# A change to a kernel

A Trainium2 kernel in raw Bass. Each change is traced through the code before it is run; then its result is given, and at the end why.

## The inputs

The reference program's inputs, by name, type and shape:

~~~text
x: float32 [50000, 128]
src: int32 [25000]
dst: int32 [25000]
edge_attr_96: float32 [25000, 96]
L0_gnn_W1: float32 [128, 128]
L0_gnn_b1: float32 [128]
L0_gnn_g1: float32 [128]
L0_gnn_be1: float32 [128]
L0_gnn_W2: float32 [128, 128]
L0_gnn_b2: float32 [128]
L0_gnn_g2: float32 [128]
L0_gnn_be2: float32 [128]
L0_gnn_Wo: float32 [128, 128]
L0_gnn_bo: float32 [128]
L1_gnn_u: float32 [64, 64]
L1_gnn_W1: float32 [288, 256]
L1_gnn_b1: float32 [256]
L1_gnn_gamma: float32 [256]
L1_gnn_beta: float32 [256]
L1_gnn_W2: float32 [256, 128]
L1_gnn_b2: float32 [128]
~~~

## The kernel

This version passes the check below. Parts that the changes do not touch are left out, as marked.

~~~python
import concourse.bass as bass
from concourse import mybir
from contextlib import ExitStack
def wait(eng, sem, value):
    if isinstance(value, int) and value <= 0:
        return
    eng.wait_ge(sem, value)
NB = 4
def unit(n, nb=NB):
    return n, n % nb, n // nb + 1
def shift(t, d, nb=NB):
    n, b, f = t
    return n + d, (b + d) % nb, f + (b + d) // nb
def pipeline(eng, total, body, nb=NB):
    loops = total // nb
    for n in range(nb):
        body(unit(n, nb))
    with eng.Fori(1, loops - 1) as i:
        for b in range(nb):
            body((i * nb + b, b, i + 1))
    for n in range((loops - 1) * nb, total):
        body(unit(n, nb))
def staged(total, stage, t, d, nb=NB):
    n = t[0]
    if not isinstance(n, int) or 0 <= n + d < total:
# ... lines 26 to 32 stand in the diff
    N, D = x.shape
    E, DE = ea.shape
    H = V1.shape[1]
    DU = u.shape[1]
    EPS = 1e-5
    TG = 4
    GE = TG * P
    GROUPS = -(-E // GE)
    EP = GROUPS * GE
    TILES = GROUPS * TG
    TQ = TILES // 2
    SKIP = 60000
    FILL_A, FILL_R = 23, 17
    NT = P * FILL_R * FILL_A
    assert N <= 1 << 16 and EP < 1 << 20
    assert NT >= N and E < EP and TILES % 2 == 0
    YW = D + DE
    BR = 5
    BLK = P * BR
    BLOCKS = N // BLK
    REST = N - BLOCKS * BLK
    UNITS = BLOCKS + 1
    assert 0 < REST <= P
    src_s = nc.dram_tensor("src_sorted", [EP], i32).ap()
    dst_s = nc.dram_tensor("dst_sorted", [EP + 2], i32).ap()
    deg_s = nc.dram_tensor("degree_by_slot", [EP], f32).ap()
    NO_EDGE = EP
    x1_slot = nc.dram_tensor("x1_by_slot", [EP + 1, D], f32).ap()
    ye_tab = nc.dram_tensor("y_e_by_node", [NT, YW], f32).ap()
    def bc(a, p, n):
        return a.rearrange("p (o d) -> p o d", o=1).to_broadcast([p, n, a.shape[1]])
    ctx = ExitStack()
    with ctx:
        def sb(name, shape, dt=f32):
            return ctx.enter_context(nc.sbuf_tensor(name, shape, dt))
        def sem(name):
            return ctx.enter_context(nc.semaphore(name))
        def sems(name, nb=NB):
            return [sem(f"{name}{b}") for b in range(nb)]
        ident = sb("ident", [P, P])
        ones = sb("ones", [P, 1])
        w1 = sb("w1", [P, D])
        w2 = sb("w2", [P, D])
        wo = sb("wo", [P, D])
        b1_row = sb("b1_row", [1, D])
        g1_bc = sb("g1_bc", [P, D])
        be1_bc = sb("be1_bc", [P, D])
        b2_row = sb("b2_row", [1, D])
        bo_bc = sb("bo_bc", [P, D])
        c2_bc = sb("c2_bc", [P, D])
        g2_col = sb("g2_col", [P, 1])
        be2_col = sb("be2_col", [P, 1])
        vx = sb("vx", [P, H])
        ve = sb("ve", [DE, H])
        vu = sb("vu", [DU, H])
        v2 = sb("v2", [P, 2, D])
        u_col = sb("u_col", [DU, 1])
        c1_col = sb("c1_col", [P, 2])
        gamma_col = sb("gamma_col", [P, 2])
        beta_col = sb("beta_col", [P, 2])
        src_idx = sb("src_idx", [P, TILES], i32)
        src_col = sb("src_col", [P, TILES])
        src_neg = sb("src_neg", [P, TILES])
        x1_idx = sb("x1_idx", [P, TILES], i32)
        put_idx = sb("put_idx", [P, TILES], i32)
        dst_col = sb("dst_col", [P, TILES], i32)
        rdeg = sb("rdeg", [P, TILES])
        de2 = sb("de2", [P, TILES])
# ... lines 101 to 105 left out
        fill_ye = fills.enter_context(nc.sbuf_tensor("fill_ye", [P, FILL_R, YW], f32))
        deg = fills.enter_context(nc.sbuf_tensor("deg", [TQ, 2 * P], f32))
        x1c = fills.enter_context(nc.sbuf_tensor("x1c", [P, D], f32))
        tile_dst = fills.enter_context(nc.sbuf_tensor("tile_dst", [TQ, 2, P + 1], i32))
        diff_hi = fills.enter_context(nc.sbuf_tensor("diff_hi", [TQ, 2, P + 1], bf16))
        diff_lo = fills.enter_context(nc.sbuf_tensor("diff_lo", [TQ, 2, P + 1], bf16))
        with ExitStack() as st:
            def tb(name, shape, dt=f32):
                return st.enter_context(nc.sbuf_tensor(name, shape, dt))
            def ps(name):
                return st.enter_context(nc.psum_tensor(name, [P, 512], f32))
            pad_src = tb("pad_src", [1, EP - E], i32)
            pad_dst = tb("pad_dst", [1, EP - E + 1], i32)
            pad_front = tb("pad_front", [1, 1], i32)
            src_t = tb("src_t", [TQ, 2 * P], i32)
            dst_t = tb("dst_t", [TQ, 2 * P], i32)
            nxt_t = tb("nxt_t", [TQ, 2 * P], i32)
# ... lines 123 to 126 left out
            prv_t = tb("prv_t", [TQ, 2 * P], i32)
            before_t = tb("before_t", [TQ, 2, P], i32)
            diff = tb("diff", [TQ, 2, P])
            pos = tb("pos", [TQ, 2 * P], i32)
# ... lines 131 to 174 left out
            weights = [
# ... lines 176 to 178 left out
                (vx[:, :], V1[0:D, :]), (ve[:, :], V1[D:D + DE, :]), (vu[:, :], V1[D + DE:, :]),
# ... lines 180 to 185 left out
            with nc.Block() as block:
# ... lines 187 to 260 left out
                def _(dve):
                    done = [0]
                    def step(ins):
                        done[0] += 1
                        ins.then_inc(v_step, 1)
                        dve.wait_ge(v_step, done[0])
                    def running_max(bufs, width):
                        k, d = 0, 1
                        while d < width:
                            dve.tensor_copy(bufs[1 - k][:, 0:d], bufs[k][:, 0:d])
                            step(dve.tensor_tensor(bufs[1 - k][:, d:width], bufs[k][:, d:width],
# ... lines 272 to 275 left out
                    step(dve.tensor_scalar(x1c[:, :], be1_bc[:, :], 0.0, None, ALU.max))
                    dve.sem_inc(c_x1, 1)
                    step(dve.bn_stats(st6[:, :], x1c[:, :]))
                    step(dve.bn_aggr(mv[:, :], st6[:, :]))
# ... lines 280 to 283 left out
                    step(dve.reciprocal(rs[:, :], rs[:, :]))
                    dve.tensor_scalar(x2n[:, :], x1c[:, :], mv[:, 0:1], rs[:, :], ALU.subtract,
                                      ALU.mult).then_inc(c_norm, 1)
                    dve.wait_ge(c_y, 1)
                    step(dve.tensor_tensor(yc[:, :], ps_y[:, 0:D], bo_bc[:, :], ALU.add))
# ... lines 289 to 292 left out
                    step(dve.tensor_tensor(same[:, :], dst_t[:, :], nxt_t[:, :], ALU.is_equal))
# ... lines 294 to 302 left out
                    step(dve.tensor_tensor(diff[:, :, :], tile_dst[:, :, 0:P], before_t[:, :, :],
                                           ALU.subtract))
                    dve.memset(diff_lo[:, :, P:P + 1], 0.0)
                    dve.memset(diff_hi[:, :, P:P + 1], float(P))
                    step(dve.tensor_copy(diff_hi[:, :, 0:P], diff[:, :, :]))
                    dve.tensor_tensor(diff_lo[:, :, 0:P], diff[:, :, :], diff_hi[:, :, 0:P], ALU.subtract)
                    dve.wait_ge(pos_ok, 1)
                    step(dve.tensor_tensor(same[:, :], dst_t[:, :], prv_t[:, :], ALU.is_equal))
                    step(dve.tensor_tensor(first[1][:, :], same[:, :], pos[:, :], ALU.mult))
                    step(dve.tensor_tensor(first[0][:, :], pos[:, :], first[1][:, :], ALU.subtract))
# ... lines 313 to 317 left out
                    step(dve.tensor_copy(firstT[0][:, 1:TQ], ps_t[0:1, P:P + TQ - 1]))
# ... lines 319 to 322 left out
                    step(dve.tensor_copy(first_in[:, :], ps_t[0:TQ, 2 * P:2 * P + 1]))
                    step(dve.tensor_scalar(first[1][:, :], first[0][:, :], first_in[:, :], -1.0, ALU.max,
# ... lines 325 to 330 left out
                    step(last)
# ... lines 332 to 381 left out
        with ExitStack() as st:
            def tb(name, shape, dt=f32):
                return [st.enter_context(nc.sbuf_tensor(f"{name}_a{b}", shape, dt)) for b in range(NB)]
            def ps(name):
                return [st.enter_context(nc.psum_tensor(f"{name}_a{b}", [P, 512], f32)) for b in range(2)]
            idx = tb("idx", [P, TG], i32)
            xg = tb("xg", [P, TG, D])
            drow = tb("drow", [P, GE + 1], i32)
            srow = tb("srow", [TQ, GE], i32)
# ... lines 391 to 409 left out
            psV = [st.enter_context(nc.psum_tensor(f"psV_a{b}", [P, 1024], f32)) for b in range(2)]
# ... lines 411 to 437 left out
            with nc.Block() as block:
                @block.sync
                def _(sp):
# ... lines 441 to 461 left out
                    def body(t):
                        staged(GROUPS, rows, t, 3)
                        staged(GROUPS, more_rows, t, 3)
                        fill(*t)
                        staged(GROUPS, store, t, -3)
# ... lines 467 to 478 left out
                def _(pool):
# ... lines 480 to 490 left out
                    def body(t):
                        staged(GROUPS, get, t, 3)
                        staged(GROUPS, affine, t, -3)
# ... lines 494 to 499 left out
                def _(pe):
# ... lines 501 to 528 left out
                    def body(t):
                        staged(GROUPS, sums, t, 1)
# ... lines 531 to 535 left out
                def _(act):
# ... lines 537 to 558 left out
                    def body(t):
                        staged(GROUPS, relu, t, -3)
                        staged(GROUPS, root, t, -1)
                        staged(GROUPS, norm, t, -1)
# ... lines 563 to 569 left out
                def _(dve):
# ... lines 571 to 632 left out
                    def body(t):
                        chain(*t)
                        staged(GROUPS, moments, t, -1)
                        staged(GROUPS, match_up, t, 2)
                        staged(GROUPS, compare, t, 1)
                        staged(GROUPS, rstd, t, -1)
                        staged(GROUPS, find, t, -1)
# ... lines 640 to 647 left out
        with ExitStack() as st:
            def tb(name, shape, dt=f32):
                return [st.enter_context(nc.sbuf_tensor(f"{name}_b{b}", shape, dt)) for b in range(NB)]
            def ps(name, n=1):
                return [st.enter_context(nc.psum_tensor(f"{name}_b{b}", [P, 512], f32)) for b in range(n)]
            idx = tb("idx", [P, TG], i32)
            pidx = tb("pidx", [P, TG], i32)
            xg = tb("xg", [P, TG, D])
            eg = tb("eg", [P, TG, DE])
            x1r = tb("x1r", [P, TG, D])
            drow = tb("drow", [P, GE + 1], i32)
# ... lines 659 to 662 left out
            eT = tb("eT", [DE, TG, P])
# ... lines 664 to 672 left out
            psA, psE = ps("psA", 2), ps("psE", 2)
            psZ, psT, psX, psY = ps("psZ")[0], ps("psT")[0], ps("psX")[0], ps("psY")[0]
# ... lines 675 to 683 left out
            eT_done = sem("b_edge_sums_with_carry")
# ... lines 685 to 702 left out
            with nc.Block() as block:
                @block.sync
                def _(sp):
# ... lines 706 to 725 left out
                    pipeline(sp, GROUPS, lambda t: staged(GROUPS, loads, t, 3))
                @block.gpsimd
                def _(pool):
# ... lines 729 to 732 left out
                    def body(t):
                        staged(GROUPS, get, t, 3)
                        staged(GROUPS, save, t, -3)
# ... lines 736 to 744 left out
                def _(pe):
                    def sums(n, b, f):
# ... lines 747 to 750 left out
                        wait(pe, eT_done, TG * (n - 1))
                        for j in range(TG):
                            pe.matmul(psA[b % 2][:, j * P:(j + 1) * P], xg[b][:, j, :], S[b][:, j, :],
                                      start=True, stop=True)
                            last = pe.matmul(psE[b % 2][0:DE, j * P:(j + 1) * P], eg[b][:, j, :], S[b][:, j, :],
                                             start=True, stop=True)
                        last.then_inc(summed, 1)
                    def product(n, b, f):
# ... lines 759 to 767 left out
                        pe.wait_ge(eT_done, TG * (n + 1))
                        wait(pe, ye_e, n)
                        for j in range(TG):
                            last = pe.transpose(psT[:, j * DE:(j + 1) * DE], eT[b][:, j, :], ident[0:DE, 0:DE])
# ... lines 772 to 785 left out
                    def body(t):
                        staged(GROUPS, turn, t, -2)
                        staged(GROUPS, sums, t, 1)
                        staged(GROUPS, outp, t, -2)
# ... lines 790 to 796 left out
                def _(act):
# ... lines 798 to 808 left out
                    def edge_mean(n, b, f):
                        wait(act, put[b], 64 * (f - 1))
                        act.wait_ge(et_done, n + 1)
                        for j in range(TG):
                            last = act.activation(ye[b][:, j, D:YW], psT[:, j * DE:(j + 1) * DE], ACT.Copy,
# ... lines 814 to 818 left out
                    def body(t):
                        staged(GROUPS, relu, t, -2)
                        staged(GROUPS, edge_mean, t, -1)
                        staged(GROUPS, root, t, -1)
                        staged(GROUPS, norm, t, -1)
# ... lines 824 to 830 left out
                def _(dve):
                    dve.memset(aT[NB - 1][:, TG - 1, :], 0.0)
                    dve.memset(eT[NB - 1][:, TG - 1, :], 0.0).then_inc(primed, 1)
                    dve.wait_ge(primed, 1)
                    def match_up(n, b, f):
                        matches(dve, drow, row_in, S, Q, summed, [aT_done, eT_done], match, n, b, f)
                    def chain(n, b, f):
                        dve.wait_ge(match, n + 1)
                        dve.wait_ge(summed, n + 1)
                        wait(dve, z_done, n - NB + 1)
                        wait(dve, et_done, n - NB + 1)
                        a = carry(dve, aT, Q, psA[b % 2], aT_done, P, n, b)
                        e = carry(dve, eT, Q, psE[b % 2], eT_done, DE, n, b)
                        for j in range(TG):
                            a(j)
                            e(j)
                    def moments(n, b, f):
                        dve.wait_ge(more_in[b], 48 * f + (16 if is_last(n) else 0))
                        dve.wait_ge(z_done, n + 1)
                        wait(dve, n_done, n - NB + 1)
                        for j in range(TG):
                            last = dve.scalar_tensor_tensor(
                                v[b][:, j, :], psZ[:, j * D:(j + 1) * D], rdeg[:, bass.ds(n * TG + j, 1)],
                                x1r[b][:, j, :], ALU.mult, ALU.add)
                        last.then_inc(v_done, 1)
                        dve.wait_ge(v_done, n + 1)
                        for j in range(TG):
                            last = dve.bn_stats(st6[b][:, j, :], v[b][:, j, :])
                        last.then_inc(small, 1)
                        dve.wait_ge(small, 3 * n + 1)
                        hold(dve)
                        for j in range(TG):
                            last = dve.bn_aggr(mv[b][:, j, :], st6[b][:, j, :])
                        last.then_inc(small, 1)
                        dve.wait_ge(small, 3 * n + 2)
                        dve.tensor_scalar(var[b][:, :], mv[b][:, :, 1], EPS, None, ALU.add).then_inc(small, 1)
                    def rows_y(n, b, f):
                        dve.wait_ge(y_done, n + 1)
                        wait(dve, put[b], 64 * (f - 1))
                        dve.tensor_tensor(ye[b][:, :, 0:D], psY[:, :].rearrange("p (t d) -> p t d", d=D),
                                          bc(bo_bc[:, :], P, TG), ALU.add).then_inc(ye_y, 1)
                    def rstd(n, b, f):
                        dve.wait_ge(std_done, n + 1)
                        dve.reciprocal(r[b][:, :], var[b][:, :]).then_inc(r1_done, 1)
                        dve.wait_ge(r1_done, n + 1)
                        dve.scalar_tensor_tensor(nmr[b][:, :], mv[b][:, :, 0], -1.0, r[b][:, :], ALU.mult,
                                                 ALU.mult).then_inc(r_done, 1)
                    def body(t):
                        chain(*t)
                        staged(GROUPS, moments, t, -1)
                        staged(GROUPS, rows_y, t, -2)
                        staged(GROUPS, rstd, t, -1)
                        staged(GROUPS, match_up, t, 2)
                    match_up(*unit(0))
                    match_up(*unit(1))
                    pipeline(dve, GROUPS, body)
                    moments(*unit(GROUPS - 1))
                    rstd(*unit(GROUPS - 1))
                    rows_y(*unit(GROUPS - 2))
                    rows_y(*unit(GROUPS - 1))
        fills.close()
        FW = YW + 1
        def size(n):
            return (REST, 1) if isinstance(n, int) and n == BLOCKS else (P, BR)
        def rows_of(t, n, c):
            pr, rr = size(n)
# ... lines 897 to 902 stand in the diff
        h0_s = sb("h0_s", [P, UNITS * BR])
        CB = 6
        with ExitStack() as st:
            def tb(name, shape, dt=f32):
                return [st.enter_context(nc.sbuf_tensor(f"{name}_c{b}", shape, dt)) for b in range(CB)]
            def t1(name, shape):
                return st.enter_context(nc.sbuf_tensor(name, shape, f32))
            xb = tb("xb", [P, BR, D])
            F = tb("F", [P, BR, FW])
            st6 = tb("st6", [P, BR, 6])
            mv = tb("mv", [P, BR, 2])
            var = tb("var", [P, BR])
            psG = st.enter_context(nc.psum_tensor("psG", [P, 512], f32))
            psH = st.enter_context(nc.psum_tensor("psH", [P, 512], f32))
            blk_in = sems("c_block_loaded", CB)
            ones_set = sem("c_ones_set")
            s_done = sem("c_sum_ready")
            small = sem("c_small_steps")
            std_done = sem("c_std_ready")
            r1_done = sem("c_rstd_ready")
            r_done = sem("c_rstd_and_shift_ready")
            n_done = sem("c_h0_ready")
            m_done = sem("c_moments_added")
            with nc.Block() as block:
                @block.sync
                def _(sp):
                    def load(n, b, f):
                        pr, rr = size(n)
                        wait(sp, m_done, n - CB + 1)
                        hold(sp)
                        sp.dma_start(xb[b][0:pr, 0:rr, :], rows_of(x, n, D)).then_inc(blk_in[b], 16)
                        sp.dma_start(F[b][0:pr, 0:rr, 0:YW], rows_of(ye_tab, n, YW)).then_inc(blk_in[b], 16)
                    pipeline(sp, UNITS, lambda t: load(*t), CB)
                @block.vector
                def _(dve):
                    for b in range(CB):
                        last = dve.memset(F[b][:, :, YW:FW], 1.0)
                    last.then_inc(ones_set, 1)
                    def moments(n, b, f):
                        pr, rr = size(n)
                        dve.wait_ge(blk_in[b], 32 * f)
                        y = F[b][0:pr, 0:rr, 0:D]
                        dve.scalar_tensor_tensor(y, xb[b][0:pr, 0:rr, :], 2.0, y, ALU.mult,
                                                 ALU.add).then_inc(s_done, 1)
                        dve.wait_ge(s_done, n + 1)
                        for j in range(rr):
                            last = dve.bn_stats(st6[b][0:pr, j, :], F[b][0:pr, j, 0:D])
                        last.then_inc(small, 1)
                        dve.wait_ge(small, 3 * n + 1)
                        hold(dve)
                        for j in range(rr):
                            last = dve.bn_aggr(mv[b][0:pr, j, :], st6[b][0:pr, j, :])
                        last.then_inc(small, 1)
                        dve.wait_ge(small, 3 * n + 2)
                        dve.tensor_scalar(var[b][0:pr, 0:rr], mv[b][0:pr, 0:rr, 1], EPS, None,
                                          ALU.add).then_inc(small, 1)
                    def rstd(n, b, f):
                        pr, rr = size(n)
                        r = h0_r[0:pr, bass.ds(n * BR, rr)]
                        dve.wait_ge(std_done, n + 1)
                        dve.reciprocal(r, var[b][0:pr, 0:rr]).then_inc(r1_done, 1)
                        dve.wait_ge(r1_done, n + 1)
                        dve.scalar_tensor_tensor(h0_s[0:pr, bass.ds(n * BR, rr)], mv[b][0:pr, 0:rr, 0], -1.0,
                                                 r, ALU.mult, ALU.mult).then_inc(r_done, 1)
                    def body(t):
                        moments(*t)
                        staged(UNITS, rstd, t, -1, CB)
                    pipeline(dve, UNITS, body, CB)
                    rstd(*unit(UNITS - 1, CB))
                @block.scalar
                def _(act):
                    def root(n, b, f):
                        pr, rr = size(n)
                        act.wait_ge(small, 3 * n + 3)
                        act.activation(var[b][0:pr, 0:rr], var[b][0:pr, 0:rr], ACT.Sqrt).then_inc(std_done, 1)
                    def norm(n, b, f):
                        pr, rr = size(n)
                        act.wait_ge(r_done, n + 1)
                        for j in range(rr):
                            h0 = F[b][0:pr, j, 0:D]
                            last = act.activation(h0, h0, ACT.Identity, bias=h0_s[0:pr, bass.ds(n * BR + j, 1)],
                                                  scale=h0_r[0:pr, bass.ds(n * BR + j, 1)])
                        last.then_inc(n_done, 1)
                    def body(t):
                        root(*t)
                        staged(UNITS, norm, t, -1, CB)
                    pipeline(act, UNITS, body, CB)
                    norm(*unit(UNITS - 1, CB))
                @block.tensor
                def _(pe):
                    pe.wait_ge(ones_set, 1)
                    def gram(n, b, f):
                        pr, rr = size(n)
                        pe.wait_ge(n_done, n + 1)
                        for j in range(rr):
                            first = isinstance(n, int) and n == 0 and j == 0
                            end = isinstance(n, int) and n == BLOCKS
                            pe.matmul(psG[:, 0:FW], F[b][0:pr, j, 0:D], F[b][0:pr, j, :], start=first, stop=end)
                            last = pe.matmul(psH[0:DE, 0:DE + 1], F[b][0:pr, j, D:YW], F[b][0:pr, j, D:FW],
                                             start=first, stop=end)
                        last.then_inc(m_done, 1)
                    pipeline(pe, UNITS, lambda t: gram(*t), CB)
                @block.gpsimd
                def _(pool):
                    pool.wait_ge(m_done, UNITS)
            gex = t1("gex", [DE, P])
            vgx = t1("vgx", [P, H])
            vge = t1("vge", [DE, H])
            cc = t1("cc", [P, 2])
            mq = t1("mq", [P, 6])
            mu = t1("mu", [P, 2])
            bvar = t1("bvar", [P, 2])
            psT = st.enter_context(nc.psum_tensor("psT_bn", [P, 512], f32))
            psX = st.enter_context(nc.psum_tensor("psX_bn", [P, 512], f32))
            psE = st.enter_context(nc.psum_tensor("psE_bn", [P, 512], f32))
            psM = st.enter_context(nc.psum_tensor("psM_bn", [P, 512], f32))
            vs = sem("n_vector_steps")
            t_done = sem("n_cross_moments_transposed")
            vg_done = sem("n_moment_products")
            pr_done = sem("n_weighted")
            q_done = sem("n_sums_ready")
            std_done = sem("n_std_ready")
            with nc.Block() as block:
                @block.tensor
# ... lines 1027 to 1033 stand in the diff
                    pe.matmul(psE[0:DE, 0:H], ge[:, 0:DE], ve[:, :], start=False, stop=True).then_inc(vg_done, 1)
                    pe.wait_ge(pr_done, 1)
                    for k in range(2):
                        hk = slice(k * P, (k + 1) * P)
                        pe.matmul(psM[:, k:k + 1], vgx[:, hk], ones[:, :], start=True, stop=False)
                        pe.matmul(psM[:, k:k + 1], vge[:, hk], ones[0:DE, :], start=False, stop=True)
                        pe.matmul(psM[:, 2 + k:3 + k], vx[:, hk], gx[:, YW:FW], start=True, stop=False)
                        pe.matmul(psM[:, 2 + k:3 + k], ve[:, hk], ge[:, DE:DE + 1], start=False, stop=True)
                        last = pe.matmul(psM[:, 4 + k:5 + k], vu[:, hk], u_col[:, :], start=True, stop=True)
# ... lines 1043 to 1049 stand in the diff
                    count = [0]
                    def step(ins):
                        count[0] += 1
                        ins.then_inc(vs, 1)
# ... lines 1054 to 1059 stand in the diff
                    dve.tensor_tensor(vgx[:, :], psX[:, 0:H], vx[:, :], ALU.mult)
                    dve.tensor_tensor(vge[:, :], psE[0:DE, 0:H], ve[:, :], ALU.mult).then_inc(pr_done, 1)
                    dve.wait_ge(q_done, 1)
                    step(dve.tensor_copy(mq[:, :], psM[:, 0:6]))
                    step(dve.tensor_tensor(bvar[:, :], mq[:, 2:4], mq[:, 2:4], ALU.mult))
                    step(dve.tensor_tensor(bvar[:, :], mq[:, 0:2], bvar[:, :], ALU.subtract))
                    step(dve.tensor_scalar(bvar[:, :], bvar[:, :], EPS, None, ALU.add))
                    step(dve.tensor_tensor(cc[:, :], mq[:, 4:6], c1_col[:, :], ALU.add))
                    step(dve.tensor_tensor(mu[:, :], mq[:, 2:4], cc[:, :], ALU.add))
                    step(dve.tensor_tensor(cc[:, :], cc[:, :], mu[:, :], ALU.subtract))
                    dve.wait_ge(std_done, 1)
                    step(dve.reciprocal(bvar[:, :], bvar[:, :]))
                    step(dve.tensor_tensor(bn_scale[:, :], bvar[:, :], gamma_col[:, :], ALU.mult))
# ... lines 1073 to 1085 stand in the diff
            st6 = tb("st6", [P, BR, 6])
            mv = tb("mv", [P, BR, 2])
            var = tb("var", [P, BR])
            r = tb("r", [P, BR])
            nmr = tb("nmr", [P, BR])
            psT = st.enter_context(nc.psum_tensor("psT_d", [P, 1024], f32))
            psE = st.enter_context(nc.psum_tensor("psE_d", [P, 1024], f32))
            psH = [st.enter_context(nc.psum_tensor(f"psH_d{k}", [P, 512], f32)) for k in range(2)]
            psO = st.enter_context(nc.psum_tensor("psO_d", [P, 1024], f32))
            blk_in = sems("d_block_loaded")
            s_done = sem("d_sum_ready")
# ... lines 1097 to 1104 stand in the diff
            v_done = sem("d_residual_added")
            small = sem("d_small_steps")
            std_done = sem("d_std_ready")
            r1_done = sem("d_rstd_ready")
            r_done = sem("d_rstd_and_shift_ready")
            n_done = sem("d_out_ready")
            stored = sems("d_out_stored")
            def products(n):
                pr, rr = size(n)
                parts = 2 if rr > 1 else 1
                w = pr * rr // parts
                return [(q, q % 2, slice(q // 2 * w, (q // 2 + 1) * w), w) for q in range(2 * parts)]
            with nc.Block() as block:
                @block.sync
                def _(sp):
                    def load(n, b, f):
                        pr, rr = size(n)
                        wait(sp, s_done, n - NB + 1)
                        wait(sp, tr_done, n - NB + 1)
                        wait(sp, hb_done, n - NB + 1)
                        hold(sp)
                        sp.dma_start(xb[b][0:pr, 0:rr, :], rows_of(x, n, D)).then_inc(blk_in[b], 16)
                        sp.dma_start(F[b][0:pr, 0:rr, :], rows_of(ye_tab, n, YW)).then_inc(blk_in[b], 16)
                    pipeline(sp, UNITS, lambda t: load(*t))
                @block.gpsimd
                def _(pool):
                    def plus_b2(n, b, f):
                        pr, rr = size(n)
                        pool.wait_ge(h0_done, n + 1)
                        wait(pool, v_done, n - NB + 1)
                        pool.tensor_tensor(hb[b][0:pr, 0:rr, :], F[b][0:pr, 0:rr, 0:D], bc(c2_bc[0:pr, :], pr, rr),
                                           ALU.add).then_inc(hb_done, 1)
                    pipeline(pool, UNITS, lambda t: plus_b2(*t))
                @block.tensor
                def _(pe):
# ... lines 1140 to 1161 stand in the diff
                        wait(pe, v_done, n)
                        for j in range(rr):
                            for k in range(2):
                                last = pe.matmul(psO[0:pr, j * D:(j + 1) * D], aH[b % 2][:, k, j * P:j * P + pr],
# ... lines 1166 to 1173 stand in the diff
                @block.scalar
                def _(act):
                    def relu(n, b, f, some):
                        wait(act, o_done, n - 1)
                        for q, k, cols, w in products(n)[some]:
                            act.wait_ge(h_done, 4 * n + q + 1)
                            act.activation(aH[b % 2][:, k, cols], psH[k][:, 0:w], ACT.Relu,
                                           bias=bn_shift[:, k:k + 1], scale=bn_scale[:, k:k + 1]
                                           ).then_inc(a_done, 1)
                    def root(n, b, f):
# ... lines 1184 to 1195 stand in the diff
                        act.wait_ge(r_done, n + 1)
                        for j in range(rr):
                            last = act.activation(o[b][0:pr, j, :], v[b][0:pr, j, :], ACT.Identity,
                                                  bias=nmr[b][0:pr, j:j + 1], scale=r[b][0:pr, j:j + 1])
                        last.then_inc(n_done, 1)
                        act.wait_ge(n_done, n + 1)
                        act.dma_start(rows_of(out, n, D), o[b][0:pr, 0:rr, :]).then_inc(stored[b], 16)
                    def body(t):
# ... lines 1204 to 1212 stand in the diff
                    for b in range(NB):
                        act.wait_ge(stored[b], 16 * ((UNITS - 1 - b) // NB + 1))
                @block.vector
                def _(dve):
                    def prepare(n, b, f):
                        pr, rr = size(n)
                        dve.wait_ge(blk_in[b], 32 * f)
                        y = F[b][0:pr, 0:rr, 0:D]
                        dve.scalar_tensor_tensor(y, xb[b][0:pr, 0:rr, :], 2.0, y, ALU.mult,
                                                 ALU.add).then_inc(s_done, 1)
                        dve.wait_ge(s_done, n + 1)
                        for j in range(rr):
                            h0 = F[b][0:pr, j, 0:D]
# ... lines 1226 to 1236 stand in the diff
                        dve.wait_ge(hb_done, n + 1)
                        wait(dve, n_done, n - NB + 1)
                        dve.tensor_tensor(v[b][0:pr, 0:rr, :],
                                          psO[0:pr, 0:rr * D].rearrange("p (r d) -> p r d", d=D),
                                          hb[b][0:pr, 0:rr, :], ALU.add).then_inc(v_done, 1)
                        dve.wait_ge(v_done, n + 1)
                        for j in range(rr):
                            last = dve.bn_stats(st6[b][0:pr, j, :], v[b][0:pr, j, :])
                        last.then_inc(small, 1)
                        dve.wait_ge(small, 3 * n + 1)
                        hold(dve)
                        for j in range(rr):
                            last = dve.bn_aggr(mv[b][0:pr, j, :], st6[b][0:pr, j, :])
                        last.then_inc(small, 1)
                        dve.wait_ge(small, 3 * n + 2)
                        dve.tensor_scalar(var[b][0:pr, 0:rr], mv[b][0:pr, 0:rr, 1], EPS, None,
                                          ALU.add).then_inc(small, 1)
                    def rstd(n, b, f):
                        pr, rr = size(n)
                        dve.wait_ge(std_done, n + 1)
                        dve.reciprocal(r[b][0:pr, 0:rr], var[b][0:pr, 0:rr]).then_inc(r1_done, 1)
                        dve.wait_ge(r1_done, n + 1)
                        dve.scalar_tensor_tensor(nmr[b][0:pr, 0:rr], mv[b][0:pr, 0:rr, 0], -1.0,
                                                 r[b][0:pr, 0:rr], ALU.mult, ALU.mult).then_inc(r_done, 1)
                    def body(t):
# ... lines 1262 to 1271 stand in the diff
_NAMES = ['x', 'src', 'dst', 'edge_attr_96', 'L0_gnn_W1', 'L0_gnn_b1', 'L0_gnn_g1', 'L0_gnn_be1', 'L0_gnn_W2',
          'L0_gnn_b2', 'L0_gnn_g2', 'L0_gnn_be2', 'L0_gnn_Wo', 'L0_gnn_bo', 'L1_gnn_u', 'L1_gnn_W1', 'L1_gnn_b1',
          'L1_gnn_gamma', 'L1_gnn_beta', 'L1_gnn_W2', 'L1_gnn_b2']
def kernel(**inputs):
    import numpy as _np
    import concourse.bacc as _bacc
    from concourse import mybir as _mybir
    from concourse.bass_utils import run_bass_kernel_spmd as _run
    nc = _bacc.Bacc("TRN2", target_bir_lowering=False, num_devices=1)
    arrays, args = {}, []
    for name in _NAMES:
        a = _np.ascontiguousarray(inputs[name])
        arrays[f"in_{name}"] = a
        args.append(nc.dram_tensor(f"in_{name}", a.shape, _mybir.dt.from_np(a.dtype), kind="ExternalInput").ap())
    shape = arrays["in_x"].shape
    args.append(nc.dram_tensor("out_0", shape, _mybir.dt.float32, kind="ExternalOutput").ap())
    build_gnn(nc, *args)
    r = _run(nc, [arrays], core_ids=[0])
    return r.results[0]["out_0"]
~~~

## The check

Each version is built for the chip and then run in the instruction-level simulator with its race detector on. The run must end, and the outputs must be finite and agree with the reference within bounds. A version can fail by a data race, a semaphore race, a deadlock, NaN or inf, wrong values, a read of memory that it has not written, or a refusal by the build. The simulator fills memory that was never written with NaN and refuses most reads of bytes that still belong to an earlier tile.

## Change 1, to the kernel above

~~~diff
--- before.py
+++ after.py
@@ -26,7 +26,7 @@
         stage(*shift(t, d, nb))
 def build_gnn(nc, x, src, dst, ea, W1, b1, g1, be1, W2, b2, g2, be2, Wo, bo,
               u, V1, c1, gamma, beta, V2, c2, out):
-    f32, i32, bf16 = mybir.dt.float32, mybir.dt.int32, mybir.dt.bfloat16
+    f32, i32, bf16, f32r = mybir.dt.float32, mybir.dt.int32, mybir.dt.bfloat16, mybir.dt.float32r
     ALU = mybir.AluOpType
     ACT = mybir.ActivationFunctionType
     P = 128
@@ -897,6 +897,8 @@
             return t[bass.ds(n * BLK, pr * rr), 0:c].rearrange("(p r) c -> p r c", r=rr)
         gx = sb("gx", [P, FW])
         ge = sb("ge", [DE, DE + 1])
+        vx_hi, vx_lo = sb("vx_hi", [P, H], f32r), sb("vx_lo", [P, H], f32r)
+        ve_hi, ve_lo = sb("ve_hi", [DE, H], f32r), sb("ve_lo", [DE, H], f32r)
         bn_scale = sb("bn_scale", [P, 2])
         bn_shift = sb("bn_shift", [P, 2])
         h0_r = sb("h0_r", [P, UNITS * BR])
@@ -1027,7 +1029,7 @@
                 def _(pe):
                     pe.wait_ge(vs, 2)
                     pe.transpose(psT[0:DE, 0:P], gx[:, D:YW], ident[:, :]).then_inc(t_done, 1)
-                    pe.wait_ge(vs, 3)
+                    pe.wait_ge(vs, 7)
                     pe.matmul(psX[:, 0:H], gx[:, 0:D], vx[:, :], start=True, stop=False)
                     pe.matmul(psX[:, 0:H], gex[:, :], ve[:, :], start=False, stop=True)
                     pe.matmul(psE[0:DE, 0:H], gx[:, D:YW], vx[:, :], start=True, stop=False)
@@ -1043,7 +1045,7 @@
                     last.then_inc(q_done, 1)
                 @block.scalar
                 def _(act):
-                    act.wait_ge(vs, 7)
+                    act.wait_ge(vs, 11)
                     act.activation(bvar[:, :], bvar[:, :], ACT.Sqrt).then_inc(std_done, 1)
                 @block.vector
                 def _(dve):
@@ -1054,6 +1056,9 @@
                         dve.wait_ge(vs, count[0])
                     step(dve.tensor_scalar(gx[:, :], psG[:, 0:FW], 1.0 / N, None, ALU.mult))
                     step(dve.tensor_scalar(ge[:, :], psH[0:DE, 0:DE + 1], 1.0 / N, None, ALU.mult))
+                    for w, hi, lo in ((vx, vx_hi, vx_lo), (ve, ve_hi, ve_lo)):
+                        step(dve.tensor_copy(hi[:, :], w[:, :]))
+                        step(dve.tensor_tensor(lo[:, :], w[:, :], hi[:, :].bitcast(f32), ALU.subtract))
                     dve.wait_ge(t_done, 1)
                     step(dve.tensor_copy(gex[:, :], psT[0:DE, 0:P]))
                     dve.wait_ge(vg_done, 1)
@@ -1073,13 +1078,13 @@
                     step(dve.tensor_tensor(bn_shift[:, :], bn_scale[:, :], cc[:, :], ALU.mult))
                     step(dve.tensor_tensor(bn_shift[:, :], bn_shift[:, :], beta_col[:, :], ALU.add))
         with ExitStack() as st:
-            def tb(name, shape, n=NB):
-                return [st.enter_context(nc.sbuf_tensor(f"{name}_d{b}", shape, f32)) for b in range(n)]
+            def tb(name, shape, n=NB, dt=f32):
+                return [st.enter_context(nc.sbuf_tensor(f"{name}_d{b}", shape, dt)) for b in range(n)]
             xb = tb("xb", [P, BR, D])
             F = tb("F", [P, BR, YW])
             hb = tb("hb", [P, BR, D])
-            hT = tb("hT", [P, BLK], 2)
-            eT = tb("eT", [DE, BLK], 2)
+            hT_hi, hT_lo = tb("hT_hi", [P, BLK], 2, f32r), tb("hT_lo", [P, BLK], 2, f32r)
+            eT_hi, eT_lo = tb("eT_hi", [DE, BLK], 2, f32r), tb("eT_lo", [DE, BLK], 2, f32r)
             aH = tb("aH", [P, 2, BLK], 2)
             v = tb("v", [P, BR, D])
             o = tb("o", [P, BR, D])
@@ -1097,8 +1102,10 @@
             h0_done = sem("d_h0_ready")
             hb_done = sem("d_h0_plus_b2")
             tr_done = sem("d_transposed")
-            hT_done = sem("d_h0T_copied")
-            eT_done = sem("d_eT_copied")
+            hi_h = sem("d_h0T_upper_ready")
+            hi_e = sem("d_eT_upper_ready")
+            lo_h = sem("d_h0T_lower_ready")
+            lo_e = sem("d_eT_lower_ready")
             h_done = sem("d_hidden_product")
             a_done = sem("d_hidden_relu")
             o_done = sem("d_output_product")
@@ -1140,22 +1147,26 @@
                     def turn(n, b, f):
                         pr, rr = size(n)
                         pe.wait_ge(h0_done, n + 1)
-                        wait(pe, hT_done, n)
-                        wait(pe, eT_done, n)
+                        wait(pe, lo_h, n)
+                        wait(pe, lo_e, n)
                         for j in range(rr):
                             pe.transpose(psT[:, j * P:j * P + pr], F[b][0:pr, j, 0:D], ident[0:pr, 0:pr])
                             last = pe.transpose(psE[0:DE, j * P:j * P + pr], F[b][0:pr, j, D:YW],
                                                 ident[0:pr, 0:pr])
                         last.then_inc(tr_done, 1)
-                    def hidden(n, b, f):
-                        pe.wait_ge(hT_done, n + 1)
-                        pe.wait_ge(eT_done, n + 1)
-                        for q, k, cols, w in products(n):
+                    def hidden(n, b, f, some):
+                        pe.wait_ge(lo_h, n + 1)
+                        pe.wait_ge(lo_e, n + 1)
+                        for q, k, cols, w in products(n)[some]:
                             wait(pe, a_done, 4 * n + q - 1)
-                            pe.matmul(psH[k][:, 0:w], vx[:, k * P:(k + 1) * P], hT[b % 2][:, cols],
-                                      start=True, stop=False)
-                            pe.matmul(psH[k][:, 0:w], ve[:, k * P:(k + 1) * P], eT[b % 2][:, cols],
-                                      start=False, stop=True).then_inc(h_done, 1)
+                            half = slice(k * P, (k + 1) * P)
+                            pe.matmul(psH[k][:, 0:w], vx_hi[:, half], hT_hi[b % 2][:, cols], start=True, stop=False)
+                            pe.matmul(psH[k][:, 0:w], vx_hi[:, half], hT_lo[b % 2][:, cols], start=False, stop=False)
+                            pe.matmul(psH[k][:, 0:w], vx_lo[:, half], hT_hi[b % 2][:, cols], start=False, stop=False)
+                            pe.matmul(psH[k][:, 0:w], ve_hi[:, half], eT_hi[b % 2][:, cols], start=False, stop=False)
+                            pe.matmul(psH[k][:, 0:w], ve_hi[:, half], eT_lo[b % 2][:, cols], start=False, stop=False)
+                            pe.matmul(psH[k][:, 0:w], ve_lo[:, half], eT_hi[b % 2][:, cols], start=False,
+                                      stop=True).then_inc(h_done, 1)
                     def outp(n, b, f):
                         pr, rr = size(n)
                         pe.wait_ge(a_done, 4 * n + len(products(n)))
@@ -1166,8 +1177,9 @@
                                                  v2[:, k, :], start=(k == 0), stop=(k == 1))
                         last.then_inc(o_done, 1)
                     def body(t):
-                        hidden(*t)
+                        hidden(*t, slice(0, 2))
                         staged(UNITS, turn, t, 1)
+                        hidden(*t, slice(2, 4))
                         outp(*t)
                     turn(*unit(0))
                     pipeline(pe, UNITS, body)
@@ -1184,12 +1196,13 @@
                         pr, rr = size(n)
                         act.wait_ge(small, 3 * n + 3)
                         act.activation(var[b][0:pr, 0:rr], var[b][0:pr, 0:rr], ACT.Sqrt).then_inc(std_done, 1)
-                    def edges(n, b, f):
+                    def upper(n, b, f):
                         pr, rr = size(n)
                         act.wait_ge(tr_done, n + 1)
                         wait(act, h_done, 4 * (n - 1))
-                        act.activation(eT[b % 2][:, 0:pr * rr], psE[0:DE, 0:pr * rr], ACT.Copy
-                                       ).then_inc(eT_done, 1)
+                        act.activation(hT_hi[b % 2][:, 0:pr * rr], psT[:, 0:pr * rr], ACT.Copy).then_inc(hi_h, 1)
+                        act.activation(eT_hi[b % 2][:, 0:pr * rr], psE[0:DE, 0:pr * rr], ACT.Copy
+                                       ).then_inc(hi_e, 1)
                     def norm(n, b, f):
                         pr, rr = size(n)
                         wait(act, stored[b], 16 * (f - 1))
@@ -1204,9 +1217,9 @@
                         relu(*t, slice(0, 2))
                         staged(UNITS, root, t, -1)
                         relu(*t, slice(2, 4))
-                        staged(UNITS, edges, t, 1)
+                        staged(UNITS, upper, t, 1)
                         staged(UNITS, norm, t, -1)
-                    edges(*unit(0))
+                    upper(*unit(0))
                     pipeline(act, UNITS, body)
                     root(*unit(UNITS - 1))
                     norm(*unit(UNITS - 1))
@@ -1226,11 +1239,16 @@
                             last = dve.tensor_scalar(h0, h0, h0_r[0:pr, bass.ds(n * BR + j, 1)],
                                                      h0_s[0:pr, bass.ds(n * BR + j, 1)], ALU.mult, ALU.add)
                         last.then_inc(h0_done, 1)
-                    def copy_T(n, b, f):
-                        pr, rr = size(n)
-                        dve.wait_ge(tr_done, n + 1)
+                    def lower(n, b, f):
+                        pr, rr = size(n)
                         wait(dve, h_done, 4 * (n - 1))
-                        dve.tensor_copy(hT[b % 2][:, 0:pr * rr], psT[:, 0:pr * rr]).then_inc(hT_done, 1)
+                        c = slice(0, pr * rr)
+                        dve.wait_ge(hi_h, n + 1)
+                        dve.tensor_tensor(hT_lo[b % 2][:, c], psT[:, c], hT_hi[b % 2][:, c].bitcast(f32),
+                                          ALU.subtract).then_inc(lo_h, 1)
+                        dve.wait_ge(hi_e, n + 1)
+                        dve.tensor_tensor(eT_lo[b % 2][:, c], psE[0:DE, c], eT_hi[b % 2][:, c].bitcast(f32),
+                                          ALU.subtract).then_inc(lo_e, 1)
                     def moments(n, b, f):
                         pr, rr = size(n)
                         dve.wait_ge(o_done, n + 1)
@@ -1262,10 +1280,10 @@
                         staged(UNITS, moments, t, -1)
                         staged(UNITS, prepare, t, 2)
                         staged(UNITS, rstd, t, -1)
-                        staged(UNITS, copy_T, t, 1)
+                        staged(UNITS, lower, t, 1)
                     prepare(*unit(0))
                     prepare(*unit(1))
-                    copy_T(*unit(0))
+                    lower(*unit(0))
                     pipeline(dve, UNITS, body)
                     moments(*unit(UNITS - 1))
                     rstd(*unit(UNITS - 1))
~~~

### Trace

1. The hunks in order.
 - Adds the name `f32r`.
 - Adds `vx_hi`, `vx_lo` of `[P, H]` and `ve_hi`, `ve_lo` of `[DE, H]` in SBUF, held to the end.
 - PE in the batch-norm block waits `vs` at 7 instead of 3.
 - ACT in that block waits 11 instead of 7.
 - DVE there gains four steps that write the split weights.
 - `tb` gains a `dt` argument. `hT`, `eT` become `hT_hi`, `hT_lo`, `eT_hi`, `eT_lo`, two slots each.
 - `hT_done`, `eT_done` become `hi_h`, `hi_e`, `lo_h`, `lo_e`.
 - `turn` waits `lo_h`, `lo_e`. `hidden` takes `some` and issues six matmuls per product.
 - The PE body splits `hidden` around `turn`.
 - ACT `edges` becomes `upper`, reading `psT` and `psE`. Its prologue and body calls follow.
 - DVE `copy_T` becomes `lower`, again reading both. Its calls follow.

2. Count of `vs`. The steps run gx 1, ge 2, then the loop gives `vx_hi` 3, `vx_lo` 4, `ve_hi` 5, `ve_lo` 6, and gex makes 7. PE's `pe.wait_ge(vs, 7)` therefore still means that gex is written. Next come mq 8, the square 9, the subtraction 10 and EPS 11, so `act.wait_ge(vs, 11)` meets a finished bvar. The transpose still waits only for 2, and DVE reaches `t_done` after value 6, so nobody waits in a ring. Only DVE increments `vs`, and `step` waits after each increment, so no other increment can satisfy these waits.

3. Are the split weights written before use? `step(dve.tensor_copy(hi[:, :], w[:, :]))` completes before the subtraction reads `hi[:, :].bitcast(f32)`, because `step` waits for it. Both subtraction inputs are in SBUF and start at partition 0, so the different-quadrant hang of the Vector page does not arise. The readers in `hidden` belong to a later `nc.Block`, and all four names are written in full, `[P, H]` and `[DE, H]`.

4. Shapes. BR is 5, so BLK is 640. `products` gives w = 320 for a full unit with q = 0..3, column slices 0:320 and 320:640, k = q % 2. The last unit has rr = 1, so w = pr and only q = 0, 1. `slice(2, 4)` is then empty and `hidden` only repeats its two waits, which are already met. Output `psH[k][:, 0:w]` is at most 320 fp32, 1280 bytes, within one 2 KiB bank. Each group has one `start=True`, then five without it, then `stop=True`; k = 0 and k = 1 lie in separate tensors of a full bank each. Per the Trainium skill's PSUM page, the later five add to the bits that the first set.

5. Operand legality. Both operands of every new matmul are f32r, contraction rows are P or DE on both sides, and the stationary width is 128. Producers write f32r directly: `tensor_copy`, `ACT.Copy`, and the `tensor_tensor` subtractions. `lower` takes one PSUM tensor and one SBUF tensor, which the one-PSUM-input rule allows. No PSUM write is narrower than four bytes. On the builder's dtype checks for f32r matmul operands the Trainium skill does not say more.

6. Space. Four weight buffers add about 4 KiB per partition for H = 256. The four transposed families take 4 × 2 × 2560 = 20 KiB where 10 KiB stood, so growth is about 14 KiB. The printed buffers of this phase are `xb`, `hb`, `v`, `o` at about 10 KiB each, `F` under 20 KiB, `aH` 10 KiB and tables around 25 KiB, far from 208 KiB. PSUM is unchanged at 2 + 2 + 2 + 2 banks.

7. Could `upper` overwrite `hT_hi` in use? Take n = 6, slot 0, last used by unit 4. ACT runs `wait(act, h_done, 4 * (n - 1))`, which is 20, all products of units 0..4. The sixth matmul carries the increment, and the page on TensorE states that matmuls complete in program order. DVE's read of `hT_hi` in `lower(4)` is also covered: `hidden(4)` waited `lo_h` 5 and `lo_e` 5 before those increments. `lower(6)` waits the same 20 before writing `hT_lo` and `eT_lo`. At n = 1 the value is 0 and the wait is skipped, with slot 1 unused so far.

8. PSUM between the engines. `upper(n)` waits `tr_done` n+1, reads `psT`, increments `hi_h`, then reads `psE` and increments `hi_e`. DVE reads `psT` only after `hi_h`, while ACT may still be in `psE`, whose two banks are different. DVE reads `psE` after `hi_e`. Is `tr_done` missing in `lower`? It reaches DVE through `hi_h`, since ACT waited for it. `turn(n+1)` waits `lo_h` and `lo_e` at n+1, which come after both DVE reads and therefore after both ACT reads.

9. Deadlock over a middle trip, n = 5. PE `hidden(5, 0:2)` needs `lo_h` 6, done in DVE body 4, and `a_done` 19 and 20, the relus of unit 4. `turn(6)` needs `h0_done` 7, from `prepare(6)` in DVE body 4, and `lo_*` 6. `hidden(5, 2:4)` needs `a_done` 21 and 22 from ACT's `relu(5, 0:2)`, which needs `h_done` 21 and 22, already issued. ACT's `root(4)` needs `small` 15 from `moments(4)`, which needs `o_done` 5 from PE body 4. Then `relu(5, 2:4)` runs, and `upper(6)` finds `tr_done` 7. DVE's `rstd(4)` follows `root(4)`, and `lower(6)` follows `upper(6)`. ACT's `norm(4)` needs `r_done` 5, from `rstd(4)`. No engine waits on something behind itself.

10. First and last trips. The prologue runs `turn(0)`, `upper(0)`, `lower(0)`; `turn(0)` needs `prepare(0)`, which precedes `lower(0)` on DVE. At the final unit `staged(..., 1)` skips `turn`, `upper` and `lower`. For that unit `outp` waits `a_done` 4n + 2, matching its two relus. Splitting `hidden` leaves the `psH` reuse wait `4 * n + q - 1` unchanged, which names the relu two products earlier.

11. Values. hi plus lo rebuilds each operand nearly to fp32, and three of four cross products are summed for both x and edge parts; only lo·lo is dropped. The split pairs match: `vx_hi·hT_hi`, `vx_hi·hT_lo`, `vx_lo·hT_hi`, and the same for `ve`. The columns of a short unit are written over `0:pr * rr` and read over 0:w with w equal to it. Nothing stale enters.

12. Weighing. No order is lost and no count disagrees. The riskiest new access is `upper` writing `hT_hi[b % 2]` on ACT while PE and DVE have used it; `wait(act, h_done, 4 * (n - 1))` closes it, through the `lo_*` waits in `hidden`. What remains is the builder's view of f32r operands and their rounding, which no printed line contradicts. The forecast is a pass.

Verdict before the run: it passes the check (chance of passing: 84 in 100).

### Result

The version passed the check.

## Why change 1 passed

A near version read memory that it had not written, or went out of bounds:

~~~text
RuntimeError: Attempt to read data for sbuf tensor gex (id: 275) accessed memory that's potentially conflicting with
  - S_a0 (line 384, 
~~~

From that version to this one:

~~~diff
--- before.py
+++ after.py
@@ -1030,5 +1030,5 @@
                     pe.wait_ge(vs, 2)
                     pe.transpose(psT[0:DE, 0:P], gx[:, D:YW], ident[:, :]).then_inc(t_done, 1)
-                    pe.wait_ge(vs, 3)
+                    pe.wait_ge(vs, 7)
                     pe.matmul(psX[:, 0:H], gx[:, 0:D], vx[:, :], start=True, stop=False)
                     pe.matmul(psX[:, 0:H], gex[:, :], ve[:, :], start=False, stop=True)
~~~

The four steps added for `vx_hi`, `vx_lo`, `ve_hi`, `ve_lo` stand before `step(dve.tensor_copy(gex[:, :], psT[0:DE, 0:P]))`, and every `step` raises the one semaphore `vs` by 1. The count that means "gex is written" therefore moves from 3 to 7: gx 1, ge 2, split weights 3 to 6, gex 7. `pe.wait_ge(vs, 7)` keeps PE behind that copy; ACT's wait likewise moves from 7 to 11, the EPS step.

The near version differs only in `pe.wait_ge(vs, 3)`. There 3 is reached by the copy into `vx_hi`, so PE may issue `pe.matmul(psX[:, 0:H], gex[:, :], ve[:, :], start=False, stop=True)` before gex holds anything. Its message names the read of gex and a conflict with `S_a0`, an earlier tile whose bytes gex reuses. In the kernel before the change, 3 was exactly the gex step, so the same line was safe there.

The rule comes from the code: a wait on a shared step counter must be at least the producer's position after insertion. The message confirms it.

The trace in hindsight. The forecast was right. Step 2 decided it: recounted, gex is 7, mq 8, the square 9, the subtraction 10 and EPS 11, and the transpose still waits for 2, which covers gx at 1. Step 12 names `upper` writing `hT_hi` as the riskiest access, while the near run shows the wait on gex; step 2 had already closed that one. Steps 5 and 12 left the builder's treatment of f32r operands open; the result settles that the build accepts them and that the values stay within bounds. It settles nothing about f32r on a chip (not run).

To carry over. When steps that raise a shared counter are inserted ahead of a producer, recount every literal wait on that counter against the producer's new position, on each engine that waits.
